# A change to a kernel

A Trainium2 kernel in raw Bass. Each change is traced through the code before it is run; then its result is given, and at the end why.

## The inputs

The reference program's inputs, by name, type and shape:

~~~text
x: float32 [16, 256, 512]
ctx_2048: float32 [16, 256, 512]
L0_xattn_ssm_kernel: float32 [32, 512]
L0_xattn_D: float32 [32]
L0_ffn_router_w: float32 [512, 8]
L0_ffn_Wa: float32 [8, 512, 128]
L0_ffn_Wb: float32 [8, 128, 512]
~~~

## The kernel

This version passes the check below. Lines that stand in the diff are not repeated here, as marked.

~~~python
from contextlib import ExitStack
import concourse.bass as bass
from concourse import mybir
F32 = mybir.dt.float32
F32R = mybir.dt.float32r
ALU = mybir.AluOpType
ACT = mybir.ActivationFunctionType
AX_X = mybir.AxisListType.X
P = 128
B = 16
HD = 8
H = 32
L = 512
NB = L // P
HALF = 2
BH = B // HALF
CH = HD * BH
REC = 36 * BH
D4 = 3 * CH
D0 = D4 + CH // 2
QREC = REC + 3 * BH
CREC = CH + 3 * BH
NREC = NB * HALF
G = 4
NG = H // G
T = G * P
E = 8
# ... lines 28 to 49 stand in the diff
        def sem(name):
            return ctx.enter_context(nc.semaphore(name))
        def bank(name):
# ... lines 53 to 121 stand in the diff
        s_e, s_eu = sem("expert_done"), sem("expert_used")
# ... lines 123 to 134 stand in the diff
                if not before(g, s, G):
                    sp.wait_ge(s_x2, head(g, s - G) + 1)
# ... lines 137 to 169 stand in the diff
                    if convs and not (last and s + 2 >= G):
# ... lines 171 to 180 stand in the diff
        @block.gpsimd
        def _(pool):
            def power(out, base, done):
                nc.gpsimd.tensor_tensor(out, base, minus_half[:, 0:1], ALU.pow).then_inc(done, 1)
            def prep(g, s):
                h = head(g, s)
                pool.wait_ge(s_c[s % 2], 16 * loads(g, s, 2))
                if not before(g, s, 1):
                    pool.wait_ge(s_cd, h)
                c = c_in[:, s % 2]
                nc.gpsimd.tensor_tensor(csum4[:], c[:, :, 0:32], c[:, :, 32:64], ALU.add).then_inc(s_cs, 1)
                pool.wait_ge(s_cs, 3 * h + 1)
                nc.gpsimd.tensor_tensor(csum2[:], csum4[:, :, 0:16], csum4[:, :, 16:32], ALU.add).then_inc(s_cs, 1)
                pool.wait_ge(s_cs, 3 * h + 2)
# ... lines 195 to 201 stand in the diff
                q = qs[:, s % 2]
                for d in (1, 2, 3):
                    nc.gpsimd.tensor_tensor(q[:, :, (d - 1) * CH:d * CH], q[:, :, D0:D0 + CH],
                                            q[:, :, D0 + d * BH:D0 + d * BH + CH], ALU.add).then_inc(s_qs, 1)
                nc.gpsimd.tensor_tensor(q[:, :, D4:D0], q[:, :, D0:D0 + 32], q[:, :, D0 + 32:D0 + 64], ALU.add)\
# ... lines 207 to 213 stand in the diff
                    pool.wait_ge(s_rt, ROUTE * (g - 1) + 1)
                power(rlen[:, i:i + 1], nn2[:, i:i + 1], s_rl)
            nc.gpsimd.memset(minus_half[:], -0.5).then_inc(s_half, 1)
            nc.gpsimd.memset(half[:], 0.5).then_inc(s_half, 1)
            nc.gpsimd.memset(comb_t[:].bitcast(F32), 0.0).then_inc(s_sel, 1)
# ... lines 219 to 225 stand in the diff
                    if (convs or s == 0) and not before(g, s, 1):
                        lengths(g, s - 1)
                    if convs and not (last and s == G - 1):
                        q_sums(g, s + 1)
            run(pool, group)
        @block.scalar
        def _(act):
            def q_out(g, s):
                h = head(g, s)
                act.wait_ge(s_qT, h + 1)
                if not before(g, s, 2):
                    act.wait_ge(s_wt, NB * (h - 1))
# ... lines 238 to 277 stand in the diff
        def _(pe):
            def transpose_blocks(out, block_of, done):
                for n in range(NB):
                    turned = pe.matmul(out[:, n * P:(n + 1) * P], block_of(n), ident, start=(n == 0),
                                       stop=(n == NB - 1), is_transpose=True, skip_group_check=True)
                turned.then_inc(done, 1)
            def turn_q(g, s):
                h = head(g, s)
                pe.wait_ge(s_qn, h + 1)
                if not before(g, s, 2):
                    pe.wait_ge(s_x2, h - 1)
                transpose_blocks(t_ps, lambda n: qn[:, n * P:(n + 1) * P], s_qT)
# ... lines 290 to 421 stand in the diff
                if r == 0:
                    dve.wait_ge(s_qs, NB * (h + 1))
                    if not before(g, s, 1):
                        dve.wait_ge(s_sum, SUMS * h)
                for f in range(HALF):
                    n = r * HALF + f
                    weighted = nc.vector.tensor_tensor(w[:, n, :], y_ps[r % 2][f][:, 0:REC], qs[:, s % 2, n, 0:REC], ALU.mult)
                weighted.then_inc(s_wt, 1)
            def sum_pairs(g, s):
                h = head(g, s)
                a = w[:, :, D0:REC]
                a2 = a.rearrange("p n (t c) -> p n t c", t=2)
                first = SUMS * h
                def add(out, in0, in1, after):
                    if after:
                        dve.wait_ge(s_sum, first + after)
# ... lines 438 to 453 stand in the diff
                h, i = head(g, s), s % G
                dve.wait_ge(s_att, h + 1)
                if not before(g, s, G):
# ... lines 457 to 482 stand in the diff
                def step(ins):
                    done[0] += 1
                    ins.then_inc(s_rt, 1)
                    dve.wait_ge(s_rt, first + done[0])
                dve.wait_ge(s_rt, first + 1)
                step(nc.vector.tensor_reduce(red[:, 0], lg[:, 0], AX_X, ALU.max))
                step(nc.vector.tensor_tensor(lg[:, 1], lg[:, 0], wide(red[:, 0]), ALU.subtract))
                step(nc.vector.scalar_tensor_tensor(lg[:, 2], lg[:, 1], 0.0, lower, ALU.is_ge, ALU.mult))
                step(nc.vector.tensor_reduce(red[:, 1], lg[:, 2], AX_X, ALU.max))
                step(nc.vector.tensor_tensor(lg[:, 3], lg[:, 2], wide(red[:, 1]), ALU.is_equal))
                step(nc.vector.scalar_tensor_tensor(lg[:, 4], lg[:, 3], -HUGE, lg[:, 1], ALU.mult, ALU.add))
                step(nc.vector.tensor_reduce(red[:, 2], lg[:, 4], AX_X, ALU.max))
                step(nc.vector.tensor_tensor(lg[:, 5], lg[:, 4], wide(red[:, 2]), ALU.is_equal))
                step(nc.vector.tensor_tensor(lg[:, 2], lg[:, 5], lower, ALU.mult))
# ... lines 497 to 554 stand in the diff
    import concourse.bacc as bacc
    from concourse.bass_utils import run_bass_kernel_spmd
    x_t = np.asarray(x).reshape(HALF, BH, H, HD, L).transpose(2, 0, 3, 1, 4).reshape(H, P, L)
    c = np.asarray(ctx_2048).reshape(HALF, BH, H, HD, NB, P)[..., ::-1].transpose(2, 5, 4, 0, 3, 1)
    c_t = np.concatenate([c, c[:, :, :, :, 0:3]], axis=4).reshape(H, P, NREC * CREC)
    consts = np.concatenate([np.eye(P, dtype=np.float32),
                             np.tile(np.arange(E, 0, -1, dtype=np.float32), (P, 1))], axis=1)
    select = np.zeros((40, E, P), np.float32)
    for e in range(E):
        select[e, e] = select[32 + e, e] = 1.0
    ins = {"x_t": x_t, "c_t": c_t, "taps": np.asarray(L0_xattn_ssm_kernel), "skip": np.asarray(L0_xattn_D).reshape(H, 1),
           "w_r": np.asarray(L0_ffn_router_w), "w_a": np.asarray(L0_ffn_Wa), "w_b": np.asarray(L0_ffn_Wb),
           "consts": consts, "select": select}
    nc = bacc.Bacc("TRN2", target_bir_lowering=False, num_devices=1)
    arrays, args = {}, []
    for name, a in ins.items():
        a = np.ascontiguousarray(a)
        arrays[f"in_{name}_dram"] = a
        args.append(nc.dram_tensor(f"in_{name}_dram", a.shape, mybir.dt.from_np(a.dtype), kind="ExternalInput").ap())
    args.append(nc.dram_tensor("out_dram", [H, P, L], F32, kind="ExternalOutput").ap())
    build(nc, *args)
    r = run_bass_kernel_spmd(nc, [arrays], core_ids=[0])
    got = np.asarray(r.results[0]["out_dram"]).reshape(H, HALF, HD, BH, L)
    return np.ascontiguousarray(got.transpose(1, 3, 0, 2, 4).reshape(B, H * HD, L))
~~~

## The check

Each version is built for the chip and then run in the instruction-level simulator with its race detector on. The run must end, and the outputs must be finite and agree with the reference within bounds. A version can fail by a data race, a semaphore race, a deadlock, NaN or inf, wrong values, a read of memory that it has not written, or a refusal by the build. The simulator fills memory that was never written with NaN and refuses most reads of bytes that still belong to an earlier tile.

## Change 1, to the kernel above

~~~diff
--- before.py
+++ after.py
@@ -28,22 +28,30 @@
 RANK = 128
 EPS = 1e-5
 HUGE = 3.0e38
-USES = E + G
 PAD = P + L
-STEPS = [[], [("T", 0)], [("T", 1)], [("T", 2)],
-         [("T", 3), ("L", 0)], [("R", 0)], [("S", 0)], [("S", 1), ("S", 2)],
-         [("S", 3)], [("S", 4)], [("S", 5)], [("S", 6), ("S", 7)],
-         [("O", 0)], [("O", 1)], [("O", 2)], [("O", 3)]]
+PARTS = [(0, 0), (0, 1), (1, 0)]
+TH = T // 2
+USES = 2 * (E + 2)
+STEPS = [[], [("T", 0), ("K", 0)], [("T", 1), ("K", 1)], [("T", 2)],
+         [("T", 3), ("L", 0)], [], [("R", 0)], [("S", 0), ("S", 1), ("S", 2)],
+         [("S", 3), ("S", 4), ("S", 5)], [("S", 6), ("S", 7), ("K", 2)], [("O", (0, 0)), ("K", 3)], [("O", (0, 1))],
+         [("O", (1, 0)), ("O", (1, 1))], [("S", 8), ("S", 9), ("S", 10)], [("S", 11), ("S", 12)],
+         [("S", 13), ("S", 14), ("S", 15)]]
+SPILL = [[("O", (2, 0))], [("O", (2, 1))], [("O", (3, 0))], [], [], [("O", (3, 1))]] + 10 * [[]]
 def head(g, s):
     return g * G + s
 def loads(g, s, ring):
     return g * (G // ring) + s // ring + 1
 def before(g, s, n):
     return isinstance(g, int) and head(g, s) < n
+def use_hidden(n):
+    return n // E * (E + 2) + n % E
+def use_output(i):
+    return i // 2 * (E + 2) + E + i % 2
 SUMS = 10
 ROUTE = 17
 def build(nc, x_t, c_t, taps, skip, w_r, w_a, w_b, consts, select, out_t):
-    padded = nc.dram_tensor("padded_taps", [H, PAD], F32, kind="Internal").ap()
+    padded = [nc.dram_tensor(f"padded_taps_{part}", [H, PAD], F32, kind="Internal").ap() for part in ("high", "low")]
     with ExitStack() as ctx:
         def sb(name, shape, dt=F32):
             return ctx.enter_context(nc.sbuf_tensor(name, shape, dt))
@@ -53,69 +61,75 @@
             return ctx.enter_context(nc.psum_tensor(name, [P, 512], F32))
         cst = sb("cst", [P, P + E])
         ident, preference = cst[:, 0:P], cst[:, P:P + E]
-        sel_f = sb("sel_f", [40, E, P])
         sel = sb("sel", [40, E, P], F32R)
         minus_half = sb("minus_half", [P, G])
-        wa = sb("wa", [P, NB, E, RANK])
+        wa = [sb(f"wa{k}", [P, NB, E, RANK], F32R) for k in range(2)]
         wb = sb("wb", [P, E, L])
-        wr = sb("wr", [P, NB, E])
-        kp = sb("kp", [H, PAD])
+        wr_f = sb("wr_f", [P, NB, E])
+        wr = [sb(f"wr{k}", [P, NB, E], F32R) for k in range(2)]
         skips = sb("skips", [H, 1])
         x_in = sb("x_in", [P, G, L])
         c_in = sb("c_in", [P, 2, NREC, CREC])
-        toep = sb("toep", [P, 2, L])
+        toep = [sb(f"toep{k}", [P, 2, L], F32R) for k in range(2)]
         csum4 = sb("csum4", [P, NREC, CH // 2])
         csum2 = sb("csum2", [P, NREC, CH // 4])
         half = sb("half", [P, NREC, BH])
         csum1 = sb("csum1", [P, NREC, BH])
         csum = sb("csum", [P, NREC, BH])
         cdiff = sb("cdiff", [P, NREC, CH])
-        pair = sb("pair", [P, 2, NREC, REC])
+        prod = sb("prod", [P, NREC, REC])
+        pair = [sb(f"pair{k}", [P, 2, NREC, REC], F32R) for k in range(2)]
+        kpp = [pair[k][0:H, 1].rearrange("p n c -> p (n c)")[:, 0:PAD] for k in range(2)]
         qn = sb("qn", [P, L])
         qs = sb("qs", [P, 2, NREC, QREC])
         w = sb("w", [P, NREC, REC])
-        u = sb("u", [P, NREC, CH])
         att = sb("att", [P, NREC, CH])
-        stat1 = sb("stat1", [P, 6])
-        mom1, mean1, dev1 = sb("mom1", [P, 2, 5]), sb("mean1", [P, 2]), sb("dev1", [P, 2])
+        kp = w[0:H].rearrange("p n c -> p (n c)")[:, 0:PAD]
+        junk = sb("junk", [P, L])
+        total1, nmean1, dev1 = sb("total1", [P, 2]), sb("nmean1", [P, 2]), sb("dev1", [P, 2])
         ve1 = sb("ve1", [P, 2])
         rstd1 = sb("rstd1", [P, 2])
         x2 = sb("x2", [P, G, L])
-        stat2 = sb("stat2", [P, 6])
-        mom2, mean2, dev2 = sb("mom2", [P, G, 5]), sb("mean2", [P, G]), sb("dev2", [P, G])
+        total2, nmean2, dev2 = sb("total2", [P, G]), sb("nmean2", [P, G]), sb("dev2", [P, G])
         ve2 = sb("ve2", [P, G])
         rstd2 = sb("rstd2", [P, G])
         nn = sb("nn", [P, G])
         nn2 = sb("nn2", [P, G])
         rlen = sb("rlen", [P, G])
         xn = sb("xn", [P, 2, L])
-        xn_t = sb("xn_t", [P, NB, T])
+        xn_t = [sb(f"xn_t{k}", [P, NB, T], F32R) for k in range(2)]
         res = sb("res", [P, G, L])
         lg = sb("lg", [P, 6, G, E])
         red = sb("red", [P, 6, G])
         ex = sb("ex", [P, G, E])
         comb = sb("comb", [P, G, E])
         comb_t = sb("comb_t", [40, T], F32R)
-        cw = sb("cw", [P, 2, T])
-        hs = sb("hs", [P, E, T])
+        cw = sb("cw", [P, 2, TH])
+        hs = sb("hs", [P, E, TH])
+        wa_f = hs[:].rearrange("p e t -> p (e t)")
+        sel_f = res[0:40].rearrange("p i l -> p (i l)")[:, 0:E * P]
         y_ps = [[bank(f"y{i}{f}") for f in range(HALF)] for i in range(2)]
         t_ps = bank("t_ps")
         m_ps = bank("m_ps")
         e_ps = [bank("e0"), bank("e1")]
         s_const, s_w, s_taps = sem("const_loaded"), sem("weights_loaded"), sem("taps_loaded")
-        s_pad0, s_padd, s_padw = sem("pad_zeroed"), sem("skip_added"), sem("padded_written")
+        s_pad0, s_padd, s_padw = sem("pad_zeroed"), sem("padded_steps"), sem("padded_written")
+        s_stage, s_wah, s_wal = sem("weights_staged"), sem("weights_high"), sem("weights_low")
+        s_wb = sem("output_weights_loaded")
         s_x = [sem(f"x_loaded{i}") for i in range(G)]
         s_c = [sem(f"c_loaded{i}") for i in range(2)]
         s_t = [sem(f"toep_loaded{i}") for i in range(2)]
         s_sel, s_selr, s_half = sem("comb_rows_zeroed"), sem("select_rounded"), sem("minus_half_ready")
-        s_bn, s_mo1, s_ve1, s_rstd1 = sem("stats1"), sem("meanvar1"), sem("var_eps1"), sem("rstd1_ready")
+        s_mo1, s_dev1, s_ve1, s_rstd1 = sem("mean_steps1"), sem("deviations1"), sem("var_eps1"), sem("rstd1_ready")
         s_cs, s_csum, s_cd, s_pair = sem("channel_sum_steps"), sem("channel_sum"), sem("channel_diff"), sem("pairs_ready")
+        s_prod, s_ph = sem("products"), sem("pairs_high")
         s_qn, s_qT, s_qev, s_qs = sem("q_normed"), sem("q_transposed"), sem("q_evacuated"), sem("q_sums")
         s_y, s_wt = sem("conv_done"), sem("weighted")
         s_sum, s_att = sem("sum_steps"), sem("att_transposed")
-        s_x2, s_bn2, s_mo2, s_ve2 = sem("x2_ready"), sem("stats2"), sem("meanvar2"), sem("var_eps2")
+        s_x2, s_mo2, s_dev2, s_ve2 = sem("x2_ready"), sem("mean_steps2"), sem("deviations2"), sem("var_eps2")
         s_rs2, s_nn0, s_nn, s_rl = sem("rstd2_ready"), sem("length_part"), sem("squared_length"), sem("rlength_ready")
-        s_res, s_xn, s_xT, s_xev = sem("residual_kept"), sem("xn_ready"), sem("xn_transposed"), sem("xn_evacuated")
+        s_res, s_xn, s_xT, s_xev = sem("residual_kept"), sem("xn_ready"), sem("xn_transposed"), sem("xn_high")
+        s_xlo = sem("xn_low")
         s_lg, s_rt, s_ex = sem("logits"), sem("routing_steps"), sem("exp_done")
         s_cT, s_cH, s_cL = sem("combine_transposed"), sem("combine_high"), sem("combine_low")
         s_cb, s_cc = sem("combine_spread"), sem("combine_copied")
@@ -123,12 +137,13 @@
         s_out = [sem(f"stored{i}") for i in range(G)]
         block = ctx.enter_context(nc.Block())
         def run(eng, group):
-            group(0, convs=True, experts=False, last=False)
-            group(1, convs=True, experts=True, last=False)
+            group(0, convs=True, experts=False, spill=False, last=False)
+            group(1, convs=True, experts=True, spill=False, last=False)
             with eng.Fori(2, NG - 1) as g:
-                group(g, convs=True, experts=True, last=False)
-            group(NG - 1, convs=True, experts=True, last=True)
-            group(NG, convs=False, experts=True, last=True)
+                group(g, convs=True, experts=True, spill=True, last=False)
+            group(NG - 1, convs=True, experts=True, spill=True, last=True)
+            group(NG, convs=False, experts=True, spill=True, last=True)
+            group(NG + 1, convs=False, experts=False, spill=True, last=True)
         @block.sync
         def _(sp):
             def load_x(g, s):
@@ -137,33 +152,40 @@
                 sp.dma_start(x_in[:, s % G, :], x_t[head(g, s)]).then_inc(s_x[s % G], 16)
             def load_c(g, s):
                 if not before(g, s, 2):
-                    sp.wait_ge(s_pair, 2 * (head(g, s) - 1))
+                    sp.wait_ge(s_prod, 2 * (head(g, s) - 1))
                 sp.dma_start(c_in[:, s % 2], c_t[head(g, s)].rearrange("p (n c) -> p n c", n=NREC))\
                     .then_inc(s_c[s % 2], 16)
             def load_toeplitz(g, s):
                 if not before(g, s, 2):
                     sp.wait_ge(s_y, NB * (head(g, s) - 1))
-                sp.dma_start(toep[:, s % 2, :], bass.AP(padded.tensor, head(g, s) * PAD + 1, [[1, P], [1, L]]))\
-                    .then_inc(s_t[s % 2], 16)
+                for k in range(2):
+                    sp.dma_start(toep[k][:, s % 2, :].bitcast(F32), bass.AP(padded[k].tensor, head(g, s) * PAD + 1, [[1, P], [1, L]]))\
+                        .then_inc(s_t[s % 2], 16)
             load_x(0, 0)
             sp.dma_start(cst[:], consts).then_inc(s_const, 16)
             load_c(0, 0)
-            sp.wait_ge(s_pad0, 1)
             sp.dma_start(kp[:, P:PAD], taps).then_inc(s_taps, 16)
             sp.dma_start(skips[:], skip).then_inc(s_taps, 16)
             load_x(0, 1)
             load_c(0, 1)
-            sp.wait_ge(s_padd, 1)
-            sp.dma_start(padded, kp[:]).then_inc(s_padw, 16)
+            sp.wait_ge(s_padd, 3)
+            for k in range(2):
+                sp.dma_start(padded[k], kpp[k].bitcast(F32)).then_inc(s_padw, 16)
             load_x(0, 2)
-            sp.wait_ge(s_padw, 16)
+            sp.dma_start(sel_f, select).then_inc(s_w, 16)
+            sp.dma_start(wr_f[:], w_r.rearrange("(c p) e -> p c e", p=P)).then_inc(s_w, 16)
+            sp.wait_ge(s_padw, 32)
             load_toeplitz(0, 0)
-            sp.dma_start(sel_f[:], select).then_inc(s_w, 16)
-            for n in range(NB):
-                sp.dma_start(wa[:, n], w_a[:, n * P:(n + 1) * P, :].rearrange("e p n -> p e n")).then_inc(s_w, 16)
-            sp.dma_start(wb[:], w_b.rearrange("e p n -> p e n")).then_inc(s_w, 16)
-            sp.dma_start(wr[:], w_r.rearrange("(c p) e -> p c e", p=P)).then_inc(s_w, 16)
-            def group(g, convs, experts, last):
+            def stage(k):
+                if k:
+                    sp.wait_ge(s_wal, k)
+                for n in range(2):
+                    sp.dma_start(wa_f[:, n * E * RANK:(n + 1) * E * RANK].rearrange("p (e n) -> p e n", e=E),
+                                 w_a[:, (2 * k + n) * P:(2 * k + n + 1) * P, :].rearrange("e p n -> p e n"))\
+                        .then_inc(s_stage, 16)
+            stage(0)
+            sp.dma_start(wb[:], w_b.rearrange("e p n -> p e n")).then_inc(s_wb, 16)
+            def group(g, convs, experts, spill, last):
                 for s in range(G):
                     if convs and not (last and s + 1 >= G):
                         load_toeplitz(g, s + 1)
@@ -171,10 +193,17 @@
                         load_c(g, s + 2)
                     if convs and not (last and s + 3 >= G):
                         load_x(g, s + 3)
+                    if before(g, 0, 1) and s == 1:
+                        stage(1)
+                    if spill and s == 2:
+                        store(g - 2, 2)
+                        store(g - 2, 3)
                 if experts:
-                    for i in range(G):
-                        sp.wait_ge(s_eu, USES * (g - 1) + E + i + 1)
-                        sp.dma_start(out_t[head(g - 1, i)], res[:, i, :]).then_inc(s_out[i], 16)
+                    store(g - 1, 0)
+                    store(g - 1, 1)
+            def store(k, i):
+                sp.wait_ge(s_eu, USES * k + use_output(i) + 1)
+                sp.dma_start(out_t[head(k, i)], res[:, i, :]).then_inc(s_out[i], 16)
             run(sp, group)
             for i in range(G):
                 sp.wait_ge(s_out[i], 16 * NG)
@@ -195,7 +224,7 @@
                 nc.gpsimd.tensor_tensor(csum1[:], csum2[:, :, 0:8], csum2[:, :, 8:16], ALU.add).then_inc(s_cs, 1)
                 pool.wait_ge(s_cs, 3 * h + 3)
                 nc.gpsimd.tensor_tensor(csum[:], csum1[:], half[:], ALU.mult).then_inc(s_csum, 1)
-                pool.wait_ge(s_ve1, 2 * h + 2)
+                pool.wait_ge(s_ve1, h + 1)
                 power(rstd1[:, s % 2:s % 2 + 1], ve1[:, s % 2:s % 2 + 1], s_rstd1)
             def q_sums(g, s):
                 pool.wait_ge(s_qev, 2 * head(g, s) + 2)
@@ -207,7 +236,7 @@
                     .then_inc(s_qs, 1)
             def lengths(g, s):
                 h, i = head(g, s), s % G
-                pool.wait_ge(s_ve2, 2 * h + 2)
+                pool.wait_ge(s_ve2, h + 1)
                 power(rstd2[:, i:i + 1], ve2[:, i:i + 1], s_rs2)
                 pool.wait_ge(s_nn, h + 1)
                 if s >= 0 and not before(g, 0, G):
@@ -219,7 +248,7 @@
             pool.wait_ge(s_half, 2)
             prep(0, 0)
             q_sums(0, 0)
-            def group(g, convs, experts, last):
+            def group(g, convs, experts, spill, last):
                 for s in range(G):
                     if convs and not (last and s == G - 1):
                         prep(g, s + 1)
@@ -238,40 +267,89 @@
                 src = t_ps[:].rearrange("p (n c) -> p n c", n=NREC)
                 nc.scalar.copy(qs[:, s % 2, :, D0:D0 + CH], src).then_inc(s_qev, 1)
                 nc.scalar.copy(qs[:, s % 2, :, REC:QREC], src[:, :, 0:3 * BH]).then_inc(s_qev, 1)
-            def keep(g, i):
-                act.wait_ge(s_x2, head(g - 1, i) + 1)
-                if not before(g, 0, 2 * G):
-                    act.wait_ge(s_out[i], 16 * (g - 1))
+            def moments(row, h, k, total, nmean, dev, steps, done):
+                nc.scalar.activation(junk[:], row, ACT.Copy, accum_out=total[:, k:k + 1]).then_inc(steps, 1)
+                act.wait_ge(steps, 2 * h + 1)
+                nc.scalar.mul(nmean[:, k:k + 1], total[:, k:k + 1], -1.0 / L).then_inc(steps, 1)
+                act.wait_ge(steps, 2 * h + 2)
+                nc.scalar.activation(junk[:], row, ACT.Square, bias=nmean[:, k:k + 1], accum_out=dev[:, k:k + 1])\
+                    .then_inc(done, 1)
+            def moments1(g, s):
+                h, k = head(g, s), s % 2
+                act.wait_ge(s_x[s % G], 16 * loads(g, s, G))
+                if not before(g, s, 2):
+                    act.wait_ge(s_qn, h - 1)
+                if not before(g, s, 3):
+                    act.wait_ge(s_dev2, h - 2)
+                elif h:
+                    act.wait_ge(s_dev1, h)
+                moments(x_in[:, s % G, :], h, k, total1, nmean1, dev1, s_mo1, s_dev1)
+            def moments2(g, s):
+                h, i = head(g, s), s % G
+                act.wait_ge(s_x2, h + 1)
+                act.wait_ge(s_dev1, min(h + 3, H) if isinstance(g, int) else h + 3)
+                moments(x2[:, i, :], h, i, total2, nmean2, dev2, s_mo2, s_dev2)
+            def split_pairs(g, s):
+                h, k = head(g, s), s % 2
+                act.wait_ge(s_prod, 2 * (h + 1))
+                if not before(g, s, 2):
+                    act.wait_ge(s_y, NB * (h - 1))
+                elif s == 1:
+                    act.wait_ge(s_padw, 32)
+                nc.scalar.copy(pair[0][:, k], prod[:]).then_inc(s_ph, 1)
+            def keep(k, i):
+                act.wait_ge(s_x2, head(k, i) + 1)
+                if not before(k, 0, G):
+                    act.wait_ge(s_out[i], 16 * k)
                 nc.scalar.copy(res[:, i, :], x2[:, i, :]).then_inc(s_res, 1)
-            def xn_out(g, i):
-                act.wait_ge(s_xT, head(g - 1, i) + 1)
-                nc.scalar.copy(xn_t[:, :, i * P:(i + 1) * P], m_ps[:].rearrange("p (c t) -> p c t", c=NB))\
+            def xn_out(k, i):
+                act.wait_ge(s_xT, head(k, i) + 1)
+                nc.scalar.copy(xn_t[0][:, :, i * P:(i + 1) * P], m_ps[:].rearrange("p (c t) -> p c t", c=NB))\
                     .then_inc(s_xev, 1)
-            def route(g):
-                act.wait_ge(s_rt, ROUTE * (g - 1) + 3)
+            def exponentials(k):
+                act.wait_ge(s_rt, ROUTE * k + 3)
                 nc.scalar.activation(ex[:], lg[:, 1], ACT.Exp).then_inc(s_ex, 1)
-                act.wait_ge(s_cT, g)
-                if before(g, 0, 2 * G):
+            def combine_high(k):
+                act.wait_ge(s_cT, k + 1)
+                if before(k, 0, G):
                     act.wait_ge(s_sel, 1)
                 nc.scalar.copy(comb_t[0:E, :], m_ps[0:E, :]).then_inc(s_cH, 1)
-            def spread(g, e):
-                act.wait_ge(s_cb, E * (g - 1) + e + 1)
-                if e >= 2:
-                    act.wait_ge(s_eu, USES * (g - 1) + e - 1)
-                nc.scalar.copy(cw[:, e % 2, :], m_ps[:]).then_inc(s_cc, 1)
-            def group(g, convs, experts, last):
+            def spread(k, n):
+                act.wait_ge(s_cb, 2 * E * k + n + 1)
+                if n >= 2:
+                    act.wait_ge(s_eu, USES * k + use_hidden(n - 2) + 1)
+                nc.scalar.copy(cw[:, n % 2, :], m_ps[:, 0:TH]).then_inc(s_cc, 1)
+            def group(g, convs, experts, spill, last):
                 for s in range(G):
+                    more = convs and not (last and s == G - 1)
                     for r in range(NB):
-                        if r == 2 and convs and not (last and s == G - 1):
+                        if r == 0 and more:
+                            moments1(g, s + 1)
+                        if r == 1 and (convs or (experts and s == 0)) and not before(g, s, 1):
+                            moments2(g, s - 1)
+                        if r == 2 and more:
+                            split_pairs(g, s + 1)
                             q_out(g, s + 1)
+                        if before(g, 0, 1) and r == 3 and s in (0, 1):
+                            act.wait_ge(s_stage, 32 * (s + 1))
+                            nc.scalar.copy(wa[0][:, 2 * s:2 * s + 2].rearrange("p n e r -> p (n e r)"), wa_f).then_inc(s_wah, 1)
+                        if before(g, 0, 1) and r == 3 and s == 2:
+                            act.wait_ge(s_w, 32)
+                            nc.scalar.copy(sel[:].rearrange("p e m -> p (e m)"), sel_f).then_inc(s_selr, 1)
+                            nc.scalar.copy(wr[0][:], wr_f[:]).then_inc(s_wah, 1)
                         for what, n in STEPS[s * NB + r] if experts else ():
                             if what == "T":
-                                keep(g, n)
-                                xn_out(g, n)
+                                xn_out(g - 1, n)
+                            if what == "K":
+                                keep(g - 1, n)
+                            if what == "L":
+                                exponentials(g - 1)
                             if what == "R":
-                                route(g)
+                                combine_high(g - 1)
                             if what == "S":
-                                spread(g, n)
+                                spread(g - 1, n)
+            moments1(0, 0)
+            split_pairs(0, 0)
             q_out(0, 0)
             run(act, group)
         @block.tensor
@@ -290,132 +368,134 @@
             def convolve(g, s, r):
                 h = head(g, s)
                 if r == 0:
-                    pe.wait_ge(s_t[s % 2], 16 * loads(g, s, 2))
-                    pe.wait_ge(s_pair, 2 * (h + 1))
+                    pe.wait_ge(s_t[s % 2], 32 * loads(g, s, 2))
+                    pe.wait_ge(s_pair, h + 1)
                 if not (before(g, s, 1) and r < 2):
                     pe.wait_ge(s_wt, NB * h + r - 1)
                 for f in range(HALF):
                     for n in range(r + 1):
-                        product = pe.matmul(y_ps[r % 2][f][:, 0:REC], toep[:, s % 2, (r - n) * P:(r - n + 1) * P],
-                                            pair[:, s % 2, n * HALF + f, :], start=(n == 0), stop=(n == r))
+                        for a, b in PARTS:
+                            product = pe.matmul(y_ps[r % 2][f][:, 0:REC], toep[a][:, s % 2, (r - n) * P:(r - n + 1) * P],
+                                                pair[b][:, s % 2, n * HALF + f, :], start=(n == 0 and (a, b) == PARTS[0]),
+                                                stop=(n == r and (a, b) == PARTS[-1]))
                 product.then_inc(s_y, 1)
             def turn_attention(g, s):
                 h = head(g, s)
                 pe.wait_ge(s_sum, SUMS * (h + 1))
                 pe.wait_ge(s_qev, 2 * min(h + 2, H) if isinstance(g, int) else 2 * (h + 2))
                 transpose_blocks(t_ps, lambda n: att[:, n * HALF:(n + 1) * HALF, :], s_att)
-            def turn_x(g, i):
-                pe.wait_ge(s_xn, head(g - 1, i) + 1)
+            def turn_x(k, i):
+                pe.wait_ge(s_xn, head(k, i) + 1)
                 if i > 0:
-                    pe.wait_ge(s_xev, head(g - 1, i))
-                elif not before(g, 0, 2 * G):
-                    pe.wait_ge(s_cc, E * (g - 1))
+                    pe.wait_ge(s_xlo, head(k, i))
+                elif not before(k, 0, G):
+                    pe.wait_ge(s_cc, 2 * E * k)
                 transpose_blocks(m_ps, lambda n: xn[:, i % 2, n * P:(n + 1) * P], s_xT)
-            def logits(g):
-                pe.wait_ge(s_xev, G * g)
-                if before(g, 0, 2 * G):
-                    pe.wait_ge(s_w, 16 * (NB + 3))
+            def logits(k):
+                pe.wait_ge(s_xlo, G * (k + 1))
+                if before(k, 0, G):
+                    pe.wait_ge(s_wal, 3)
                 for i in range(G):
                     for n in range(NB):
-                        product = pe.matmul(m_ps[:, i * E:(i + 1) * E], xn_t[:, n, i * P:(i + 1) * P], wr[:, n, :],
-                                            start=(i == 0 and n == 0), stop=(n == NB - 1), skip_group_check=True)
+                        for a, b in PARTS:
+                            product = pe.matmul(m_ps[:, i * E:(i + 1) * E], xn_t[a][:, n, i * P:(i + 1) * P], wr[b][:, n, :],
+                                                start=(i == 0 and n == 0 and (a, b) == PARTS[0]),
+                                                stop=(n == NB - 1 and (a, b) == PARTS[-1]), skip_group_check=True)
                 product.then_inc(s_lg, 1)
-            def turn_combine(g):
-                pe.wait_ge(s_rt, ROUTE * g)
+            def turn_combine(k):
+                pe.wait_ge(s_rt, ROUTE * (k + 1))
                 for i in range(G):
                     turned = pe.matmul(m_ps[0:E, i * P:(i + 1) * P], comb[:, i, :], ident, start=(i == 0),
                                        stop=(i == G - 1), is_transpose=True, skip_group_check=True)
                 turned.then_inc(s_cT, 1)
-            def expert_bank(g, n):
-                if n >= 2 or not before(g, 0, 2 * G):
-                    pe.wait_ge(s_eu, USES * (g - 1) + n - 1)
-            def hidden(g, e):
-                if e == 0:
-                    pe.wait_ge(s_cL, g)
-                    if before(g, 0, 2 * G):
+            def expert_bank(k, use):
+                if use >= 2 or not before(k, 0, G):
+                    pe.wait_ge(s_eu, USES * k + use - 1)
+            def hidden(k, n):
+                half, e = n // E, n % E
+                rows = slice(half * TH, (half + 1) * TH)
+                if n == 0:
+                    pe.wait_ge(s_cL, k + 1)
+                    if before(k, 0, G):
                         pe.wait_ge(s_selr, 1)
                 else:
-                    pe.wait_ge(s_cc, E * (g - 1) + e)
-                pe.matmul(m_ps[:], sel[:, e, :], comb_t[:], start=True, stop=True).then_inc(s_cb, 1)
-                expert_bank(g, e)
-                for n in range(NB):
-                    product = pe.matmul(e_ps[e % 2][:], wa[:, n, e, :], xn_t[:, n, :], start=(n == 0), stop=(n == NB - 1))
+                    pe.wait_ge(s_cc, 2 * E * k + n)
+                pe.matmul(m_ps[:, 0:TH], sel[:, e, :], comb_t[:, rows], start=True, stop=True).then_inc(s_cb, 1)
+                expert_bank(k, use_hidden(n))
+                for c in range(NB):
+                    for a, b in PARTS:
+                        product = pe.matmul(e_ps[n % 2][:, 0:TH], wa[a][:, c, e, :], xn_t[b][:, c, rows],
+                                            start=(c == 0 and (a, b) == PARTS[0]), stop=(c == NB - 1 and (a, b) == PARTS[-1]))
                 product.then_inc(s_e, 1)
-            def outputs(g, i):
-                expert_bank(g, E + i)
-                if i == 0:
-                    pe.wait_ge(s_eu, USES * (g - 1) + E)
-                for e in range(E):
-                    product = pe.matmul(e_ps[i % 2][:], hs[:, e, i * P:(i + 1) * P], wb[:, e, :],
+            def outputs(k, i, part):
+                if part == 0:
+                    expert_bank(k, use_output(i))
+                    if i % 2 == 0:
+                        pe.wait_ge(s_eu, USES * k + use_output(i))
+                    if before(k, 0, G) and i == 0:
+                        pe.wait_ge(s_wb, 16)
+                for e in range(part * E // 2, (part + 1) * E // 2):
+                    product = pe.matmul(e_ps[i % 2][:], hs[:, e, i % 2 * P:(i % 2 + 1) * P], wb[:, e, :],
                                         start=(e == 0), stop=(e == E - 1))
-                product.then_inc(s_e, 1)
-            def group(g, convs, experts, last):
+                if part == 1:
+                    product.then_inc(s_e, 1)
+            def group(g, convs, experts, spill, last):
                 for s in range(G):
                     for r in range(NB):
                         if convs:
                             convolve(g, s, r)
-                        if r == 0 and (convs or s == 0) and not before(g, s, 1):
+                        if r == 0 and (convs or (experts and s == 0)) and not before(g, s, 1):
                             turn_attention(g, s - 1)
                         if r == 2 and convs and not (last and s == G - 1):
                             turn_q(g, s + 1)
+                        for what, n in SPILL[s * NB + r] if spill else ():
+                            outputs(g - 2, *n)
                         for what, n in STEPS[s * NB + r] if experts else ():
                             if what == "T":
-                                turn_x(g, n)
+                                turn_x(g - 1, n)
                             if what == "L":
-                                logits(g)
+                                logits(g - 1)
                             if what == "R":
-                                turn_combine(g)
+                                turn_combine(g - 1)
                             if what == "S":
-                                hidden(g, n)
+                                hidden(g - 1, n)
                             if what == "O":
-                                outputs(g, n)
+                                outputs(g - 1, *n)
             pe.wait_ge(s_const, 16)
             turn_q(0, 0)
             run(pe, group)
         @block.vector
         def _(dve):
-            def variance(row, k, h, to, s_stats, s_steps, s_done):
-                stat, mom, mean, dev, ve = to
-                m = mom[:, k]
-                nc.vector.bn_stats(stat[:], row).then_inc(s_stats, 1)
-                dve.wait_ge(s_stats, h + 1)
-                nc.vector.tensor_tensor(m[:, 0:3], stat[:, 0:3], stat[:, 3:6], ALU.add).then_inc(s_steps, 1)
-                nc.vector.tensor_tensor(m[:, 3:4], stat[:, 1:2], stat[:, 4:5], ALU.subtract).then_inc(s_steps, 1)
-                dve.wait_ge(s_steps, 3 * h + 2)
-                nc.vector.tensor_scalar(mean[:, k:k + 1], m[:, 1:2], 0.5, None, ALU.mult)
-                nc.vector.scalar_tensor_tensor(m[:, 4:5], m[:, 3:4], L / 4, m[:, 3:4], ALU.mult, ALU.mult).then_inc(s_steps, 1)
-                dve.wait_ge(s_steps, 3 * h + 3)
-                nc.vector.tensor_tensor(dev[:, k:k + 1], m[:, 4:5], m[:, 2:3], ALU.add).then_inc(s_done, 1)
-                dve.wait_ge(s_done, 2 * h + 1)
-                nc.vector.tensor_scalar(ve[:, k:k + 1], dev[:, k:k + 1], 1.0 / L, EPS, ALU.mult, ALU.add).then_inc(s_done, 1)
-            def moments(g, s):
-                h, k = head(g, s), s % 2
-                dve.wait_ge(s_x[s % G], 16 * loads(g, s, G))
-                variance(x_in[:, s % G, :], k, h, (stat1, mom1, mean1, dev1, ve1), s_bn, s_mo1, s_ve1)
+            def var_eps(h, k, dev, ve, s_dev, s_ve):
+                dve.wait_ge(s_dev, h + 1)
+                nc.vector.tensor_scalar(ve[:, k:k + 1], dev[:, k:k + 1], 1.0 / L, EPS, ALU.mult, ALU.add).then_inc(s_ve, 1)
             def norm_q(g, s):
                 h, k = head(g, s), s % 2
                 dve.wait_ge(s_rstd1, h + 1)
                 if not before(g, s, 1):
                     dve.wait_ge(s_qT, h)
-                nc.vector.tensor_scalar(qn[:], x_in[:, s % G, :], mean1[:, k:k + 1], rstd1[:, k:k + 1],
-                                        ALU.subtract, ALU.mult).then_inc(s_qn, 1)
-            def pairs(g, s):
-                h, k = head(g, s), s % 2
-                c = c_in[:, k]
+                nc.vector.tensor_scalar(qn[:], x_in[:, s % G, :], nmean1[:, k:k + 1], rstd1[:, k:k + 1],
+                                        ALU.add, ALU.mult).then_inc(s_qn, 1)
+            def products(g, s):
+                h = head(g, s)
+                c = c_in[:, s % 2]
                 dve.wait_ge(s_csum, h + 1)
                 if not before(g, s, 1):
-                    dve.wait_ge(s_pair, 2 * h)
+                    dve.wait_ge(s_pair, h)
                 nc.vector.tensor_tensor(
                     cdiff[:].rearrange("p n (k b) -> p n k b", b=BH), c[:, :, 0:CH].rearrange("p n (k b) -> p n k b", b=BH),
                     csum[:].unsqueeze(2).to_broadcast([P, NREC, HD, BH]), ALU.subtract).then_inc(s_cd, 1)
-                if not before(g, s, 2):
-                    dve.wait_ge(s_y, NB * (h - 1))
                 for d in (1, 2, 3):
-                    nc.vector.tensor_tensor(pair[:, k, :, (d - 1) * CH:d * CH], c[:, :, 0:CH],
+                    nc.vector.tensor_tensor(prod[:, :, (d - 1) * CH:d * CH], c[:, :, 0:CH],
                                             c[:, :, d * BH:d * BH + CH], ALU.mult)
-                nc.vector.tensor_tensor(pair[:, k, :, D4:D0], c[:, :, 0:32], c[:, :, 32:64], ALU.mult).then_inc(s_pair, 1)
+                nc.vector.tensor_tensor(prod[:, :, D4:D0], c[:, :, 0:32], c[:, :, 32:64], ALU.mult).then_inc(s_prod, 1)
                 dve.wait_ge(s_cd, h + 1)
-                nc.vector.scalar_tensor_tensor(pair[:, k, :, D0:REC], cdiff[:], 2.0, c[:, :, 0:CH], ALU.mult, ALU.mult).then_inc(s_pair, 1)
+                nc.vector.scalar_tensor_tensor(prod[:, :, D0:REC], cdiff[:], 2.0, c[:, :, 0:CH], ALU.mult, ALU.mult)\
+                    .then_inc(s_prod, 1)
+            def split_pairs(g, s):
+                h, k = head(g, s), s % 2
+                dve.wait_ge(s_ph, h + 1)
+                nc.vector.tensor_tensor(pair[1][:, k], prod[:], pair[0][:, k].bitcast(F32), ALU.subtract).then_inc(s_pair, 1)
             def weigh(g, s, r):
                 h = head(g, s)
                 dve.wait_ge(s_y, NB * h + r + 1)
@@ -438,16 +518,14 @@
                     nc.vector.tensor_tensor(out, in0, in1, ALU.add).then_inc(s_sum, 1)
                 dve.wait_ge(s_wt, NB * (h + 1))
                 add(a, a, w[:, :, 0:CH], 0)
-                add(u[:], w[:, :, CH:2 * CH], w[:, :, 2 * CH:D4], 0)
+                if not before(g, s, 1):
+                    dve.wait_ge(s_att, h)
+                add(att[:], w[:, :, CH:2 * CH], w[:, :, 2 * CH:D4], 0)
                 add(a2, a2, w[:, :, D4:D0].unsqueeze(2).to_broadcast([P, NREC, 2, CH // 2]), 1)
-                add(a, a, u[:], 3)
+                add(a, a, att[:], 3)
                 for d in (1, 2, 3):
                     k, lo, after = d * BH, (d - 1) * CH, 2 * d + 2
-                    out = a
-                    if d == 3:
-                        out = att[:]
-                        if not before(g, s, 1):
-                            dve.wait_ge(s_att, h)
+                    out = att[:] if d == 3 else a
                     add(out[:, :, k:CH], a[:, :, k:CH], w[:, :, lo:lo + CH - k], after)
                     add(out[:, :, 0:k], a[:, :, 0:k], w[:, :, lo + CH - k:lo + CH], after)
             def residual(g, s):
@@ -457,26 +535,33 @@
                     dve.wait_ge(s_res, h - G + 1)
                 nc.vector.tensor_tensor(x2[:, i, :], t_ps[:], x_in[:, i, :], ALU.add).then_inc(s_x2, 1)
                 dve.wait_ge(s_x2, h + 1)
-                variance(x2[:, i, :], i, h, (stat2, mom2, mean2, dev2, ve2), s_bn2, s_mo2, s_ve2)
+            def lengths(g, s):
+                h, i = head(g, s), s % G
+                var_eps(h, i, dev2, ve2, s_dev2, s_ve2)
                 dve.wait_ge(s_rs2, h + 1)
                 nc.vector.scalar_tensor_tensor(nn[:, i:i + 1], rstd2[:, i:i + 1], rstd2[:, i:i + 1], dev2[:, i:i + 1],
                                                ALU.mult, ALU.mult).then_inc(s_nn0, 1)
                 dve.wait_ge(s_nn0, h + 1)
                 nc.vector.tensor_scalar(nn2[:, i:i + 1], nn[:, i:i + 1], 1e-24, None, ALU.max).then_inc(s_nn, 1)
-            def norm_x(g, i):
-                n = head(g - 1, i)
+            def norm_x(k, i):
+                n = head(k, i)
                 dve.wait_ge(s_rs2, n + 1)
-                if i >= 2 or not before(g, 0, 2 * G):
+                if i >= 2 or not before(k, 0, G):
                     dve.wait_ge(s_xT, n - 1)
-                nc.vector.tensor_scalar(xn[:, i % 2, :], x2[:, i, :], mean2[:, i:i + 1], rstd2[:, i:i + 1],
-                                        ALU.subtract, ALU.mult).then_inc(s_xn, 1)
-            def scale_logits(g):
-                dve.wait_ge(s_lg, g)
-                dve.wait_ge(s_rl, G * g)
+                nc.vector.tensor_scalar(xn[:, i % 2, :], x2[:, i, :], nmean2[:, i:i + 1], rstd2[:, i:i + 1],
+                                        ALU.add, ALU.mult).then_inc(s_xn, 1)
+            def xn_low(k, i):
+                dve.wait_ge(s_xev, head(k, i) + 1)
+                high = xn_t[0][:, :, i * P:(i + 1) * P].bitcast(F32)
+                nc.vector.tensor_tensor(xn_t[1][:, :, i * P:(i + 1) * P], m_ps[:].rearrange("p (c t) -> p c t", c=NB),
+                                        high, ALU.subtract).then_inc(s_xlo, 1)
+            def scale_logits(k):
+                dve.wait_ge(s_lg, k + 1)
+                dve.wait_ge(s_rl, G * (k + 1))
                 nc.vector.tensor_tensor(lg[:, 0], m_ps[:, 0:G * E].rearrange("p (i e) -> p i e", i=G),
                                         rlen[:].unsqueeze(2).to_broadcast([P, G, E]), ALU.mult).then_inc(s_rt, 1)
-            def route(g):
-                first = ROUTE * (g - 1)
+            def route(k):
+                first = ROUTE * k
                 done = [1]
                 wide = lambda a: a.unsqueeze(2).to_broadcast([P, G, E])
                 lower = preference.unsqueeze(1).to_broadcast([P, G, E])
@@ -497,58 +582,79 @@
                 step(nc.vector.tensor_reduce(red[:, 3], lg[:, 2], AX_X, ALU.max))
                 step(nc.vector.tensor_tensor(lg[:, 4], lg[:, 2], wide(red[:, 3]), ALU.is_equal))
                 step(nc.vector.tensor_tensor(lg[:, 0], lg[:, 3], lg[:, 4], ALU.add))
-                dve.wait_ge(s_ex, g)
+                dve.wait_ge(s_ex, k + 1)
                 step(nc.vector.tensor_tensor(lg[:, 5], ex[:], lg[:, 0], ALU.mult))
                 step(nc.vector.reduce_sum(red[:, 4], lg[:, 5], AX_X))
                 step(nc.vector.reciprocal(red[:, 5], red[:, 4]))
                 step(nc.vector.tensor_tensor(comb[:], lg[:, 5], wide(red[:, 5]), ALU.mult))
-                dve.wait_ge(s_cH, g)
+            def combine_low(k):
+                dve.wait_ge(s_cH, k + 1)
                 nc.vector.tensor_tensor(comb_t[32:32 + E, :], m_ps[0:E, :], comb_t[0:E, :].bitcast(F32), ALU.subtract)\
                     .then_inc(s_cL, 1)
-            def weigh_hidden(g, e):
-                dve.wait_ge(s_e, USES * (g - 1) + e + 1)
-                dve.wait_ge(s_cc, E * (g - 1) + e + 1)
-                nc.vector.tensor_tensor(hs[:, e, :], e_ps[e % 2][:], cw[:, e % 2, :], ALU.mult).then_inc(s_eu, 1)
-            def finish(g, i):
-                dve.wait_ge(s_e, USES * (g - 1) + E + i + 1)
-                dve.wait_ge(s_res, head(g - 1, i) + 1)
+            def weigh_hidden(k, n):
+                dve.wait_ge(s_e, USES * k + use_hidden(n) + 1)
+                dve.wait_ge(s_cc, 2 * E * k + n + 1)
+                nc.vector.tensor_tensor(hs[:, n % E, :], e_ps[n % 2][:, 0:TH], cw[:, n % 2, :], ALU.mult).then_inc(s_eu, 1)
+            def finish(k, i):
+                dve.wait_ge(s_e, USES * k + use_output(i) + 1)
+                dve.wait_ge(s_res, head(k, i) + 1)
                 nc.vector.tensor_tensor(res[:, i, :], e_ps[i % 2][:], res[:, i, :], ALU.add).then_inc(s_eu, 1)
-            nc.vector.memset(kp[:, 0:P], 0.0).then_inc(s_pad0, 1)
-            moments(0, 0)
+            nc.vector.memset(kp[:, 0:P], 0.0)
             dve.wait_ge(s_taps, 32)
             nc.vector.tensor_tensor(kp[:, P:P + 1], kp[:, P:P + 1], skips[:], ALU.add).then_inc(s_padd, 1)
+            dve.wait_ge(s_padd, 1)
+            nc.vector.tensor_copy(kpp[0], kp).then_inc(s_padd, 1)
+            dve.wait_ge(s_padd, 2)
+            nc.vector.tensor_tensor(kpp[1], kp, kpp[0].bitcast(F32), ALU.subtract).then_inc(s_padd, 1)
+            var_eps(0, 0, dev1, ve1, s_dev1, s_ve1)
             norm_q(0, 0)
-            pairs(0, 0)
-            def group(g, convs, experts, last):
+            products(0, 0)
+            split_pairs(0, 0)
+            def group(g, convs, experts, spill, last):
                 for s in range(G):
                     more = convs and not (last and s == G - 1)
                     for r in range(NB):
+                        if r == 3 and more:
+                            split_pairs(g, s + 1)
                         if convs:
                             weigh(g, s, r)
-                        if r == 0 and more:
-                            moments(g, s + 1)
-                        if r == 1 and (convs or s == 0) and not before(g, s, 1):
+                        if r == 1 and more:
+                            var_eps(head(g, s + 1), (s + 1) % 2, dev1, ve1, s_dev1, s_ve1)
+                        if r == 1 and (convs or (experts and s == 0)) and not before(g, s, 1):
                             residual(g, s - 1)
                         if r == 1 and more:
                             norm_q(g, s + 1)
                         if r == 2 and more:
-                            pairs(g, s + 1)
+                            products(g, s + 1)
+                        if r == 2 and (convs or (experts and s == 0)) and not before(g, s, 1):
+                            lengths(g, s - 1)
                         if r == NB - 1 and convs:
                             sum_pairs(g, s)
                         if experts and s == 0:
-                            norm_x(g, r)
-                        if before(g, 0, 1) and s == 1 and r == 0:
-                            dve.wait_ge(s_w, 16 * (NB + 3))
-                            nc.vector.tensor_copy(sel[:], sel_f[:]).then_inc(s_selr, 1)
+                            norm_x(g - 1, r)
+                        if before(g, 0, 1) and r == 3 and s in (1, 2):
+                            dve.wait_ge(s_wah, s)
+                            nc.vector.tensor_tensor(wa[1][:, 2 * s - 2:2 * s].rearrange("p n e r -> p (n e r)"), wa_f,
+                                                    wa[0][:, 2 * s - 2:2 * s].rearrange("p n e r -> p (n e r)").bitcast(F32),
+                                                    ALU.subtract).then_inc(s_wal, 1)
+                        if before(g, 0, 1) and r == 3 and s == 3:
+                            dve.wait_ge(s_wah, 3)
+                            nc.vector.tensor_tensor(wr[1][:], wr_f[:], wr[0][:].bitcast(F32), ALU.subtract).then_inc(s_wal, 1)
+                        for what, n in SPILL[s * NB + r] if spill else ():
+                            if n[1]:
+                                finish(g - 2, n[0])
                         for what, n in STEPS[s * NB + r] if experts else ():
+                            if what == "T":
+                                xn_low(g - 1, n)
                             if what == "L":
-                                scale_logits(g)
+                                scale_logits(g - 1)
+                                route(g - 1)
                             if what == "R":
-                                route(g)
+                                combine_low(g - 1)
                             if what == "S":
-                                weigh_hidden(g, n)
-                            if what == "O":
-                                finish(g, n)
+                                weigh_hidden(g - 1, n)
+                            if what == "O" and n[1]:
+                                finish(g - 1, n[0])
             run(dve, group)
 def kernel(x, ctx_2048, L0_xattn_ssm_kernel, L0_xattn_D, L0_ffn_router_w, L0_ffn_Wa, L0_ffn_Wb):
     import numpy as np
~~~

### Trace

1. The diff, in order.
- Constants: `PARTS`, `TH`=256, `USES`=20, a new `STEPS`, `SPILL`, `use_hidden`, `use_output`.
- Buffers: `wa`, `wr`, `toep`, `pair`, `xn_t` become high/low F32R pairs. `kp` lies in `w`, `kpp` in `pair[k][0:H, 1]`, `wa_f` in `hs`, `sel_f` in `res`. `u` and the bn_stats buffers go; `prod`, `junk` and the sums come in.
- Semaphores: `s_stage`, `s_wah`, `s_wal`, `s_wb`, `s_dev1`, `s_dev2`, `s_prod`, `s_ph`, `s_xlo`.
- `run`: a `spill` flag and a further call `group(NG + 1, convs=False, experts=False, spill=True, last=True)`.
- SP: two padded tensors, staged weights, split stores.
- Pool: `s_ve1` and `s_ve2` thresholds become `h + 1`; `group` takes `spill`.
- ACT: moments, high splits, half-width spreads.
- PE: three-part products, half-width experts, spilled outputs.
- DVE: low splits, `lengths` apart from `residual`, split outputs.

2. Space. The limit is about 208 KiB, about 212,800 bytes per partition. The running sum:
- `cst` 544, `sel` 4096, `wa` 32768, `wb` 16384, router 384: 54176.
- `x_in` 8192, `c_in` 5632, `toep` 8192, sums 2048 (`csum4` 1024, `csum2` 512, three of 256 make 2304 in all): 54176 + 8192 + 5632 + 8192 + 2304 = 78496.
- `cdiff` 2048, `prod` 9216, `pair` 36864, `qn` 2048, `qs` 19968, `w` 9216, `att` 2048, `junk` 2048: 161952.
- `x2` 8192, `xn` 4096, `xn_t` 16384, `res` 8192, `lg`/`red`/`ex`/`comb` 1120, `comb_t` 2048, `cw` 2048, `hs` 8192: 212224.
- Small columns: 16 + 4 + 40 + 128 = 188. Total 212412, which is about 400 below the limit. The allocator's padding is not printed, so the sum shows no overflow.
- Banks: four `y`, `t_ps`, `m_ps`, two `e`, eight in all.

3. Does the aliased `kp` start-up race? The memset writes columns 0:128 and the taps DMA 128:640, so the removed `s_pad0` wait guarded disjoint bytes. The skip add raises `s_padd` to 1, the high copy to 2, the low subtract to 3. SP waits `s_padd, 3` before both stores. ACT's `split_pairs(0, 1)` waits `s_padw, 32` before overwriting `pair[0][:, 1]`; DVE's write of `pair[1][:, 1]` waits `s_ph` ≥ 2 behind that. `w` is next written by `weigh` on DVE, later in that queue and behind chains from `s_padd`. Closed.

4. Does weight staging deadlock? `stage(0)` gives `s_stage`=32. ACT at s=0, r=3 copies to `wa[0][:, 0:2]`, `s_wah`=1. DVE at s=1, r=3 waits 1 and gives `s_wal`=1. SP in s=1 waits for that, then `stage(1)` gives 64, for which ACT at s=1, r=3 waits. DVE up to that point needs only ACT work at s=1, r≤2 (`s_ph` ≥ 3). No cycle. ACT's router copy gives `s_wah`=2 or 3 by s=2, and DVE's last waits are 2 and 3. `logits(0)` waits `s_wal, 3`. Closed.

5. Are junk and the statistics columns ordered? In slot h, `moments1` of head h+1 waits `s_dev2` ≥ h-1, which is `moments2` of head h-2, the last user of `junk`. `moments2` of head h-1 waits `s_dev1` ≥ h+2, so it follows that `moments1`. At g=NG, s=0 head is 31 and `min(34, 32)` gives 32. `nmean2` column i is rewritten only after `s_x2` for the same column, and DVE's `norm_x` stands earlier in the DVE queue. Closed.

6. Does the expert numbering agree? Uses run S0–S7 = 0..7, O0, O1 = 8, 9, S8–S15 = 10..17, O2, O3 = 18, 19. `STEPS` and `SPILL` issue them in just that order, with O2/O3 in slots 0–5 of the next group before S0 in slot 7. Bank parity equals use parity for both kinds. `expert_bank` for use 10 waits 20k+9, which covers use 8. Outputs 2 wait 20k+18, all hidden parts. `hs[:, 0]` is rewritten after `s_e` ≥ 20k+11, past both first outputs. Agreed.

7. Does `res` survive? `keep(k, 2)` at slot 9 waits `s_out[2]` ≥ 16k; SP stores (k-1, 2) in its s=2 round of that same group, after use 18 of k-1, issued by slot 1. `sel_f` is read by ACT in group 0, before any `keep`. Closed.

8. What does each engine do in the new call `group(9, convs=False, experts=False, spill=True, last=True)`?
- PE: `if r == 0 and (convs or (experts and s == 0))` is false, so only `outputs(7, ...)` run.
- ACT: moments2 has the same `experts` condition, so nothing runs.
- DVE: `residual` and `lengths` have it too, so only `finish(7, 2)` and `finish(7, 3)` run.
- SP: `store(7, 2)` and `store(7, 3)`.
- Pool: its hunk changes only the signature. The line after it is printed unchanged: `if (convs or s == 0) and not before(g, s, 1):` then `lengths(g, s - 1)`. It carries no `experts` term.

9. Run Pool's line by hand. At g=0, s=0: `before` is true, skipped. At g=1, s=0: `lengths(1, -1)`, head 3, waits `s_ve2` ≥ 4; DVE makes it. At g=8, s=0: head 31, waits `s_ve2` ≥ 32; DVE's `lengths(8, -1)` runs because `experts` is true, giving 32. At g=9, s=0: `before(9, 0, 1)` is 36 < 1, false, and `s == 0` holds, so `lengths(9, -1)` runs with h = 9*4-1 = 35. Its first line is `pool.wait_ge(s_ve2, h + 1)`, that is 36.

10. Can `s_ve2` reach 36? Its only increment is `.then_inc(s_ve, 1)` in DVE's `var_eps`, called for `s_ve2` from DVE's `lengths`. That runs once per head: groups 0 to 7 give heads 0..30, group 8 gives head 31. The total is 32. In group 9 DVE calls none. Pool stops at 32 of 36 for ever. The same wait had no such trip before, since `run` ended with `group(NG, ...)`.

11. Weighing. The start-up aliases, staging, counters and banks of steps 3 to 7 close, and the space sum stays below the limit. Pool's wait for 36 in the added last group is met on every schedule, though only at the end; outputs may be stored by then, but the Pool block cannot finish and the run must end to pass. The forecast is a hang on `s_ve2`.

Verdict before the run: it deadlocks (chance of passing: 3 in 100).

### Result

The version deadlocked.

~~~text
DeadlockException: Deadlock detected!
simulate(): machine quiescent with 7 timeline(s) still parked — deadlock:
  The program has branches, so an instruction said to be still to come may never run.
  Core 0: PL is stuck at I-764 (TensorTensor, kernel.py:213): var_eps2 (Sem142) is 32 and must be >= 36. Everything found on this core that adds to it has run; DVE I-5967 (TensorScalarPtr, kernel.py:471) is the last in program order.
  Core 0: DVE is stuck at I-6096 (EventSemaphore, just after kernel.py:601): barrier_Pool_Activation_PE_DVE_SP_release (Sem97) is 0 and must be >= 1. PL I-6101 (EventSemaphore) would add 4, but comes 5 instructions after I-764, where PL is stuck.
  Core 0: PE is stuck at I-6094 (EventSemaphore, just after kernel.py:438): barrier_Pool_Activation_PE_DVE_SP_release (Sem97) is 0 and must be >= 1. PL I-6101 (EventSemaphore) would add 4, but comes 5 instructions after I-764, where PL is stuck.
  Core 0: SP is stuck at I-6098 (EventSemaphore): barrier_Pool_Activation_PE_DVE_SP_release (Sem97) is 0 and must be >= 1. PL I-6101 (EventSemaphore) would add 4, but comes 5 instructions after I-764, where PL is stuck.
  Core 0: ACT is stuck at I-6092 (EventSemaphore, just after kernel.py:321): barrier_Pool_Activation_PE_DVE_SP_release (Sem97) is 0 and must be >= 1. PL I-6101 (EventSemaphore) would add 4, but comes 5 instructions after I-764, where PL is stuck.
~~~

## Trying a fix

Steps 8 to 10 found this fault: Pool, parked at `pool.wait_ge(s_ve2, h + 1)` with h = 35, is the message's PL line, `var_eps2` 32 against 36. The other four engines wait only for Pool's barrier release. Pool's condition needs the `experts` term its three peers carry.

~~~diff
--- before.py
+++ after.py
@@ -253,5 +253,5 @@
                     if convs and not (last and s == G - 1):
                         prep(g, s + 1)
-                    if (convs or s == 0) and not before(g, s, 1):
+                    if (convs or (experts and s == 0)) and not before(g, s, 1):
                         lengths(g, s - 1)
                     if convs and not (last and s == G - 1):
~~~

In group 9 the new term is false, so Pool issues nothing there; in group 8 `experts` is true and head 31 still gets its lengths, so the counts stay at 32. Groups 0 to 7 have `convs` true and do not change. All other engines had already reached the closing barrier. What remains is numerical agreement, or a race report that the deadlock may have kept back. Chance of passing: 88 in 100.

The patched version passed the check.

The run confirms the repair: all engines finish, and outputs and race checks pass; the patched version was not run on a chip. The patch cures the fault by dropping a Pool call that has no head to serve. It adds no order and gives up no overlap or other part of the change. Ending Pool's calls at `group(NG, ...)` would mend it too, since Pool has no work in the added group.

## Why change 1 failed

The deciding rule comes from the code: a wait must not exceed the sum of the increments that its producers can make. Before the change `run` ended with `group(NG, ...)`, so `s == 0` alone never named a head past the last one. A chip would be harmed too: the wait is unsatisfiable there, and the Trainium skill's page "Debugging Trainium Hangs" names unsatisfiable semaphore waits as a cause of hangs.

The trace in hindsight. The forecast was right, and steps 8 to 10 decided it.

Step 9 stands: head(9, 0) is 36, so `before(9, 0, 1)` is false. Step 2's items from `cdiff` to `junk` add to 83456, and 78496 + 83456 = 161952; the later items add to 50272, giving 212224, so the sum stands.

Two phrases are false, without weight for the verdict: step 2's "sums 2048", which its own bracket corrects to the 2304 that it adds, and step 4's "`s_wah`=2 or 3" for ACT's router copy, which is the third increment and gives 3.

The patched version keeps the aliases, the staging and the numbering of steps 3 to 7, so those doubts are settled for the simulator. Every Pool line is printed, in the kernel or in the diff.

To carry over. When a change adds a trailing call of a shared per-group function, run each engine's body for that call, including conditions the diff leaves alone, and compare every wait with the total its producers can reach.
